# FFN quantiser step: added same-engine ordering tokens for the shared h, amax, shift and scaled-value buffers

A Trainium2 kernel in raw Bass for eight cores, reviewed for correctness before it was run.

## The reference

~~~python
import numpy as np
import jax
import jax.numpy as jnp
def _softmax(x, axis=-1):
    return jax.nn.softmax(x, axis=axis)
def _gelu(x):
    return jax.nn.gelu(x, approximate=True)
def _silu(x):
    return jax.nn.silu(x)
def _sigmoid(x):
    return jax.nn.sigmoid(x)
def _layernorm(x, axis=-1, eps=1e-5):
    m = jnp.mean(x, axis=axis, keepdims=True)
    v = jnp.var(x, axis=axis, keepdims=True)
    return (x - m) / jnp.sqrt(v + eps)
def _scatter_add(tgt, idx, src, axis=0):
    return tgt.at[idx].add(src)
def _segment_sum(src, seg, n):
    return jax.ops.segment_sum(src, seg, n)
kernel_name = 'mk_seq_preln_d1_jaxref_1024_4841b5'
def setup_inputs(seed: int = 0):
    np.random.seed(seed)
    _w = jnp.asarray
    def _L0_attn_setup():
        import jax, jax.numpy as jnp
        import numpy as np
        B, N, DIM = (4, 8192, 1024)
        H, DH, W = (16, 64, 128)
        INNER = H * DH
        key = jax.random.key(seed)
        k0, k1, k2, k3 = jax.random.split(key, 4)
        s = 0.02
        return {'x': jax.random.normal(k0, (B, N, DIM), jnp.float32), 'wq': jax.random.normal(k1, (DIM, INNER), jnp.float32) * s, 'wkv': jax.random.normal(k2, (DIM, 2 * INNER), jnp.float32) * s, 'wo': jax.random.normal(k3, (INNER, DIM), jnp.float32) * s, 'bo': jnp.zeros((DIM,), jnp.float32)}
    _L0_attn_in = _L0_attn_setup()
    def _L0_ffn_setup():
        import jax, jax.numpy as jnp
        import numpy as np
        BLOCK = 16
        _GRID = jnp.array([0.0, 0.5, 1.0, 1.5, 2.0, 3.0, 4.0, 6.0], dtype=jnp.float32)
        _MID = jnp.array([0.25, 0.75, 1.25, 1.75, 2.5, 3.5, 5.0], dtype=jnp.float32)
        def fp4_quant_dequant(x):
            shape = x.shape
            xb = x.reshape(shape[:-1] + (shape[-1] // BLOCK, BLOCK))
            scale = jnp.max(jnp.abs(xb), axis=-1, keepdims=True) / 6.0
            scale = jnp.maximum(scale, jnp.float32(1e-12))
            xn = xb / scale
            idx = jnp.searchsorted(_MID, jnp.abs(xn))
            q = _GRID[idx] * jnp.sign(xn) * scale
            return q.reshape(shape)
        def fp4_linear(x, w):
            xq = fp4_quant_dequant(x)
            wq = fp4_quant_dequant(w)
            return jnp.einsum('bsk,nk->bsn', xq, wq)
        key = jax.random.key(seed)
        k1, k2, k3, k4 = jax.random.split(key, 4)
        H, I = (1024, 2816)
        x = jax.random.normal(k1, (4, 4096, H), dtype=jnp.float32)
        w_gate = jax.random.normal(k2, (I, H), dtype=jnp.float32) * 0.02
        w_up = jax.random.normal(k3, (I, H), dtype=jnp.float32) * 0.02
        w_down = jax.random.normal(k4, (H, I), dtype=jnp.float32) * 0.02
        return {'x': x, 'w_gate': w_gate, 'w_up': w_up, 'w_down': w_down}
    _L0_ffn_in = _L0_ffn_setup()
    _d = {
        "L0_attn_x": _L0_attn_in["x"],
        "L0_attn_wq": _L0_attn_in["wq"],
        "L0_attn_wkv": _L0_attn_in["wkv"],
        "L0_attn_wo": _L0_attn_in["wo"],
        "L0_attn_bo": _L0_attn_in["bo"],
        "L0_ffn_w_gate": _L0_ffn_in["w_gate"],
        "L0_ffn_w_up": _L0_ffn_in["w_up"],
        "L0_ffn_w_down": _L0_ffn_in["w_down"],
    }
    _x0 = _d["L0_attn_x"]
    _d["L0_attn_x"] = jax.random.normal(jax.random.fold_in(jax.random.key(seed), 1), (32, 2048, 1024), dtype=_x0.dtype)
    del _x0
    return _d
def reference(L0_attn_x, L0_attn_wq, L0_attn_wkv, L0_attn_wo, L0_attn_bo, L0_ffn_w_gate, L0_ffn_w_up, L0_ffn_w_down):
    def _L0_attn_ref(x, wq, wkv, wo, bo):
        import jax, jax.numpy as jnp
        import numpy as np
        B, N, DIM = (4, 8192, 1024)
        H, DH, W = (16, 64, 128)
        INNER = H * DH
        b, n, _ = x.shape
        h, dh, w = (H, DH, W)
        scale = dh ** (-0.5)
        q = x @ wq
        k, v = jnp.split(x @ wkv, 2, axis=-1)
        def to_windows(t):
            t = t.reshape(b, n, h, dh).transpose(0, 2, 1, 3)
            return t.reshape(b * h, n // w, w, dh)
        qw, kw, vw = map(to_windows, (q, k, v))
        def add_prev_window(t):
            tp = jnp.pad(t, ((0, 0), (1, 0), (0, 0), (0, 0)))
            return jnp.concatenate([tp[:, :-1], tp[:, 1:]], axis=2)
        kw, vw = (add_prev_window(kw), add_prev_window(vw))
        sim = jnp.einsum('bwid,bwjd->bwij', qw, kw) * scale
        i, j = (w, 2 * w)
        causal = jnp.triu(jnp.ones((i, j), bool), j - i + 1)
        neg = -jnp.finfo(sim.dtype).max
        sim = jnp.where(causal, neg, sim)
        attn = jax.nn.softmax(sim, axis=-1)
        out = jnp.einsum('bwij,bwjd->bwid', attn, vw)
        out = out.reshape(b, h, n, dh).transpose(0, 2, 1, 3).reshape(b, n, h * dh)
        return out @ wo + bo
    def _L0_ffn_ref(x, w_gate, w_up, w_down):
        import jax, jax.numpy as jnp
        import numpy as np
        BLOCK = 16
        _GRID = jnp.array([0.0, 0.5, 1.0, 1.5, 2.0, 3.0, 4.0, 6.0], dtype=jnp.float32)
        _MID = jnp.array([0.25, 0.75, 1.25, 1.75, 2.5, 3.5, 5.0], dtype=jnp.float32)
        def fp4_quant_dequant(x):
            shape = x.shape
            xb = x.reshape(shape[:-1] + (shape[-1] // BLOCK, BLOCK))
            scale = jnp.max(jnp.abs(xb), axis=-1, keepdims=True) / 6.0
            scale = jnp.maximum(scale, jnp.float32(1e-12))
            xn = xb / scale
            idx = jnp.searchsorted(_MID, jnp.abs(xn))
            q = _GRID[idx] * jnp.sign(xn) * scale
            return q.reshape(shape)
        def fp4_linear(x, w):
            xq = fp4_quant_dequant(x)
            wq = fp4_quant_dequant(w)
            return jnp.einsum('bsk,nk->bsn', xq, wq)
        gate = fp4_linear(x, w_gate)
        y = fp4_linear(x, w_up)
        h = jax.nn.silu(gate) * y
        return fp4_linear(h, w_down)
    x = L0_attn_x
    x = x + _L0_attn_ref(_layernorm(x, axis=-1), L0_attn_wq, L0_attn_wkv, L0_attn_wo, L0_attn_bo)
    x = x + _L0_ffn_ref(_layernorm(x, axis=-1), L0_ffn_w_gate, L0_ffn_w_up, L0_ffn_w_down)
    return x
~~~

## The kernel before

This version failed with a data race:

~~~text
RaceCondition: Single-core race (core 0)
WRITE(far) without proper synchronization with prior op READ(far) which is DVE instruction #2034, but this WRITE is only synchronized with DVE instructions through #2031.
Prior Instruction I-9002 : DVE TensorScalarPtr out=[dt.float32@far_set:[[10848, 128], [1, 512]]] in=[dt.float32@far_set+4704:[[10848, 128], [1, 512]], -0.9999995231628418, dt.float32@far_set+3456:[[10848, 128], [1, 32], [0, 16]]] op0=AluOpType.mult reverse0=False op1=AluOpType.mult reverse1=False apply_transpose=False is_tensor_scalar_addr=False is_scalar_tensor_tensor=True is_tensor_tensor_scan=False negate_second_output=False  update:S[s_dve]++1
Current Instruction I-9005 : DVE TensorTensor wait:S[s_pe]>=1038 out=[dt.float32@far_set+4704:[[10848, 128], [1, 512]]] in=[dt.float32@far_set+3680:[[10848, 128], [1, 512]], dt.float32@ps_set+1024:[[4096, 128], [1, 512]]] op=AluOpType.mult  update:S[s_dve]++1
~~~

Parts that the change does not touch are left out, as marked.

~~~python
import numpy as np
import ml_dtypes
from contextlib import ExitStack
import concourse.bass as bass
import concourse.mybir as mybir
from concourse.bass_utils import run_bass_kernel_spmd
F32 = mybir.dt.float32
BF16 = mybir.dt.bfloat16
AF = mybir.ActivationFunctionType
ALU = mybir.AluOpType
AX = mybir.AxisListType
NCORES = 8
SEQ = 2048
DM = 1024
H = 16
W = 128
FI = 2816
CHUNK = 512
PAIRS = H // 2
CPS = SEQ // CHUNK
A_WQ = 0
A_WK = 8192
A_WV = 16384
A_WO = 24576
A_XNT = 32768
A_QZ = A_XNT + 2 * 4096
A_KR = A_QZ + 2 * 1024
A_VR = A_KR + 8 * 1024
VSLOTS = 9
A_VZ = A_VR + VSLOTS * 1040
A_P = A_VZ + 1040
A_PT = A_P + 4 * 1024
A_AO = A_PT + 4 * 1024
A_AOT = A_AO + 4 * 256
A_XN = A_AOT + 2 * 4096
A_JNK = A_XN + 2 * 1024
A_R = A_JNK + 1024
A_WOUT = A_R + 2 * 512
A_ZK = A_WOUT + 2 * 512
A_END = A_ZK + 128
WGQ = 0
WUQ = 22528
WDQ = 45056
F_XQT = 67584
F_XQ = F_XQT + 2 * 1024
F_HQ = F_XQ + 1024
F_HQT = F_HQ + 2 * FI
F_R = F_HQT + 2 * FI
F_JNK = F_R + 2 * 512
F_END = F_JNK + 1024
NBF = max(A_END, F_END)
Q_V = 0
Q_W = 1024
Q_S = 2048
Q_AM = 3072
Q_SC = Q_AM + 128
Q_RC = Q_SC + 256
LN = Q_RC + 128
NM = LN + 64
RS = NM + 16
EXPO = RS + 8
OV = EXPO + 8
B_XL = OV
B_XR = B_XL + 2 * 1024
B_WX = B_XR + 2 * 1024
B_BO = B_WX + 2 * 512
G_SG = OV
G_H = G_SG + 1024
G_HX = G_H + 1024
G_X1 = G_HX + 1024
G_XR = G_X1 + 2 * 1024
NF32 = max(B_BO + 1024, G_XR + 2 * 1024)
PS_D = 0
PS_AV = 1024
PS_S = 2048
LO_C = 1.15 * 4194304.0
SQ_K = float(np.sqrt(0.18 * 4194304.0))
SHRINK = -(1.0 - 2.0 ** -21)
SLICES = [(j * 512, min(512, FI - j * 512)) for j in range((FI + 511) // 512)]
NS = len(SLICES)
DOWN_K = [0, 0, 6, 6, 5, 5]
ENGS = ("sync", "scalar", "vector", "tensor", "gpsimd")
class Sem:
    def __init__(self, nc, es, name):
        self.h = es.enter_context(nc.semaphore(name))
# ... lines 86 to 102 left out
class Line:
# ... lines 104 to 106 left out
    def step(self, fn, after=()):
# ... lines 108 to 110 left out
        def run(e):
            held = need[-1:] if inline else []
            for s, k in need[:len(need) - len(held)]:
                e.wait_ge(s.h, k)
# ... lines 115 to 132 left out
    def fresh(self, after):
        need = []
        for tok in after:
            if tok is not None and self.passed.get(tok[0].name, 0) < tok[1]:
                self.passed[tok[0].name] = tok[1]
                need.append(tok)
        return need
class Core:
    def __init__(self, nc, es):
        self.nc, self.es = nc, es
        self.prog = Prog(nc)
        self.pe = Line(self.prog, "tensor", Sem(nc, es, "s_pe"), False)
        self.act = Line(self.prog, "scalar", Sem(nc, es, "s_act"), True)
        self.dve = Line(self.prog, "vector", Sem(nc, es, "s_dve"), True)
        self.pool = Line(self.prog, "gpsimd", Sem(nc, es, "s_pool"), False)
        self.sp = Line(self.prog, "sync", Sem(nc, es, "s_sp"), False)
        self.lines = (self.pe, self.act, self.dve, self.pool, self.sp)
        self.slots = []
        self.bfar = es.enter_context(nc.sbuf_tensor("bfar", [128, NBF], BF16))
        self.far = es.enter_context(nc.sbuf_tensor("far", [128, NF32], F32))
        self.ps = es.enter_context(nc.psum_tensor("ps", [128, 4096], F32))
        self.mask = es.enter_context(nc.sbuf_tensor("mask_sb", [W, W], BF16))
        self.ident = es.enter_context(nc.sbuf_tensor("ident_sb", [W, W], BF16))
# ... lines 156 to 170 left out
class Quant:
# ... lines 172 to 175 left out
    def amax(self, g, src, nw, after):
        c, nb = self.c, nw // 16
        self.tmp[g] = c.dve.step(lambda e: e.tensor_reduce(
            out=c.f(Q_AM + (g % 3) * 32, [[1, nb], [1, 1]]), in_=src,
            axis=AX.X, op=ALU.max, apply_absolute_value=True), after)
    def scale(self, g, nw):
        c, nb = self.c, nw // 16
        self.tmp[g] = c.dve.step(lambda e: e.tensor_scalar(
            out=c.f(Q_SC + (g % 3) * 32, [[1, nb]]), in0=c.f(Q_AM + (g % 3) * 32, [[1, nb]]),
            scalar1=1.0 / 6.0, scalar2=1e-12, op0=ALU.mult, op1=ALU.max), [self.tmp[g]])
    def recip(self, g, nw):
        c, nb = self.c, nw // 16
# ... lines 188 to 219 left out
def ln_scalars(c, base, col, n, stats):
# ... lines 221 to 224 left out
    tok = c.pool.step(lambda e: e.tensor_scalar(
        out=nm, in0=sm, scalar1=-1.0 / DM, scalar2=None, op0=ALU.mult), stats)
    tok = c.pool.step(lambda e: e.tensor_tensor(out=t1, in0=nm, in1=nm, op=ALU.mult), [tok])
    tok2 = c.pool.step(lambda e: e.tensor_scalar(
        out=ve, in0=ssq, scalar1=1.0 / DM, scalar2=None, op0=ALU.mult), [])
    tok = c.pool.step(lambda e: e.tensor_tensor(out=ve, in0=ve, in1=t1, op=ALU.subtract),
                      [tok, tok2])
    tok = c.pool.step(lambda e: e.tensor_scalar(
        out=ve, in0=ve, scalar1=0.0, scalar2=1e-5, op0=ALU.max, op1=ALU.add), [tok])
    tok = c.pool.step(lambda e: e.tensor_tensor(out=rstd, in0=ve, in1=half, op=ALU.pow), [tok])
    tok = c.pool.step(lambda e: e.tensor_tensor(out=t1, in0=rstd, in1=rstd, op=ALU.mult), [tok])
# ... lines 236 to 241 left out
def attention(c, d, n_tok):
# ... lines 243 to 262 left out
    def xl(T, at=0):
        base = B_XR + (T - 2) * DM if T in (2, 3) else B_XL + (T % 2) * DM
        return c.f(base, [[1, DM]])
    def load_x(T):
        sem = s_x[T] if T in (2, 3) else s_x[T % 2]
        free = t_xn.get(T - 4 if T in (4, 5) else T - 2) if T >= 4 else None
        t_x[T] = sp.dma(lambda e: e.dma_start(
            out=xl(T), in_=d["x"][T * 128:(T + 1) * 128, :]), sem, [free])
# ... lines 271 to 328 left out
    def turn_x_pe(T):
        t, col = T % 4, PS_S + (T % 2) * 1024
        def fn(e):
            for k in range(8):
                ins = e.matmul(c.p(col + k * 128, [[1, 128]]),
                               c.b(A_XN + (T % 2) * DM + k * 128, [[1, 128]]), c.ident[:],
                               start=True, stop=True)
            return ins
        tok = pe.step(fn, [t_ident, t_xnt.get(T - 2), t_xn[T]])
        t_xnt[T] = dve.step(lambda e: e.tensor_copy(
            out=c.b(A_XNT + t * 128, [[512, 8], [1, 128]]),
            in_=c.p(col, [[128, 8], [1, 128]])), [tok])
    bank_free = [None, None]
    count = [0]
    def group(lhs, rhs, after):
# ... lines 344 to 385 left out
    def evac_v(T, half, bank, col, tok):
        after = T - VSLOTS + 1
        old = t_av[(after // 4 * 8 + 7, after % 4 // 2)] if after > 0 else None
        t_ve[(T, half)] = bank_free[bank] = act.step(lambda e: e.activation(
            out=c.b(A_VR + (T % VSLOTS) * 1040 + half * 520, [[65, 8], [1, 64]]),
# ... lines 391 to 405 left out
    def load_xr(T):
        t_xr[T] = sp.dma(lambda e: e.dma_start(
            out=c.f(B_XR + (T % 2) * DM, [[1, DM]]),
            in_=d["x"][T * 128:(T + 1) * 128, :]), s_xr[T % 2],
            [t_x1[T - 2] if T >= 2 else t_xn[T + 2]])
    def add_bo(T):
        xr = c.f(B_XR + (T % 2) * DM, [[1, DM]])
        t_xb[T] = pool.step(lambda e: e.tensor_tensor(
            out=xr, in0=xr, in1=c.f(B_BO, [[1, DM]]), op=ALU.add), [t_bo, t_xr[T]])
    def order(n, w):
        swapped = w == 0 and (n // 8) % CPS != 0 and (n // 8) % 2 == 0
        return (128, 0) if swapped else (0, 128)
    def scores(n, hf):
        cc, p = n // 8, n % 8
        kb = A_KR + p * 1024
        qb = A_QZ + (n % 2) * 1024
        def fn(e):
            for wi in range(2):
# ... lines 424 to 426 left out
                for j in range(2):
                    lhs = c.b(qb + j * 512 + w * 128, [[1, 128]])
                    out = col + j * 256
                    if w == 0 and cc % CPS == 0:
                        e.matmul(c.p(out, [[1, 128]]), lhs, c.b(A_ZK, [[1, 128]]),
                                 start=(j == 0), stop=False)
                        e.matmul(c.p(out + 128, [[1, 128]]), lhs, c.b(kb + here, [[1, 128]]),
                                 start=False, stop=False)
                    elif here == 0:
                        e.matmul(c.p(out, [[1, 256]]), lhs, c.b(kb, [[896, 2], [1, 128]]),
                                 start=(j == 0), stop=False)
                    else:
                        e.matmul(c.p(out, [[1, 256]]), lhs, c.b(kb + here - 128, [[1, 256]]),
                                 start=(j == 0), stop=False)
                ins = e.matmul(c.p(col + order(n, w)[1], [[256, 2], [1, 128]]), c.mask[:],
                               bass.AP(c.ident, 0, [[W, 128], [0, 2], [1, 128]]),
                               start=False, stop=True)
            return ins
        t_sim[(n, hf)] = pe.step(fn, [t_const, t_mask, t_ident, t_qe[n], t_ke[n],
                                      t_exp.get((n - 1, hf))])
    def rowmax(n, hf):
        s = (2 * n + hf) % 4
        t_max[(n, hf)] = dve.step(lambda e: e.tensor_reduce(
            out=c.f(NM + s * 4, [[1, 4], [1, 1]]),
            in_=c.p(PS_S + hf * 1024, [[256, 4], [1, 256]]),
            axis=AX.X, op=ALU.max, negate=True), [t_exp.get((n - 2, hf)), t_sim[(n, hf)]])
    def expo(n, hf, ks):
        s = (2 * n + hf) % 4
# ... lines 455 to 466 left out
    def weighted(n, hf):
# ... lines 468 to 473 left out
        def fn(e):
            for wi in range(2):
                w = 2 * hf + wi
                T = cc * 4 + w
                cur = A_VR + (T % VSLOTS) * 1040
                prev = A_VR + ((T - 1) % VSLOTS) * 1040
                if w == 0 and cc % CPS == 0:
                    prev = A_VZ
                at = order(n, w)
                for j in range(2):
# ... lines 484 to 486 left out
                    e.matmul(c.p(col + i * 65, [[1, 65]]), c.b(pt + at[0], [[1, 128]]),
                             c.b(prev + hcol, [[1, 65]]), start=True, stop=False)
                    ins = e.matmul(c.p(col + i * 65, [[1, 65]]), c.b(pt + at[1], [[1, 128]]),
                                   c.b(cur + hcol, [[1, 65]]), start=False, stop=True)
            return ins
        t_av[(n, hf)] = pe.step(fn, vtok + [t_norm.get((n - 1, hf)), t_pt[(n, hf)]])
# ... lines 493 to 523 left out
    def rounding():
        load_wx(0)
        load_wx(1)
        for g in range(len(jobs) + 1):
            cur, prev = g < len(jobs), g >= 1
            if cur:
                nw = jobs[g][4]
                src = c.f(B_WX + (g % 2) * 512, [[16, nw // 16], [1, 16]])
                q.amax(g, src, nw, [t_wx[g]])
                yield
            if prev:
                src_, dst, r0, at, pw, _ = jobs[g - 1]
                if squares:
# ... lines 537 to 539 left out
            if cur:
                q.scale(g, nw)
            if prev:
                q.round(g - 1, pw)
                yield
            if cur:
                q.recip(g, nw)
            if prev:
                so = (g - 1) % 2
                tok = q.put(g - 1, c.b(A_WOUT + so * 512, [[16, pw // 16], [1, 16]]), pw,
# ... lines 550 to 563 left out
    def fill(share):
        while done[0] < share * total and done[0] <= total + 8:
            done[0] += 1
            if next(passes, "end") == "end":
# ... lines 568 to 583 left out
            load_x(T + 4)
    for T in range(4):
        proj_v(T, 0)()
    later = proj_q(0)
    later()
    proj_k(0)
    for T in (4, 5):
        square_sum(T)
        plain_sum(T)
    scalars(4)
    for T in (4, 5):
        normalize(T)
        turn_x(T)
        load_x(T + 2)
    for T in (6, 7):
        square_sum(T)
        plain_sum(T)
    scalars(6)
    head = 0.03
    fill(head)
    for n in range(n_units + 1):
        cc, p = n // 8, n % 8
        live = n < n_units
        nxt = n + 1 < n_units
        more = live and cc + 1 < n_chunks
        base1, base2 = (cc + 1) * 4, (cc + 2) * 4
        ahead = live and base2 < n_tiles
        def upto(part):
            fill(head + (1 - head) * min(1.0, (n + part) / (n_units - 2)))
        extra = []
        if more and p in (0, 1, 4, 5):
            T = base1 + {0: 0, 1: 1, 4: 2, 5: 3}[p]
            extra = [(proj_v, T, 0), (proj_v, T, 1)]
        if live and p in (2, 3, 6, 7) and cc >= 1:
            T = base1 - 8 + {2: 0, 3: 1, 6: 2, 7: 3}[p]
            extra = [(proj_o, T, 0), (proj_o, T, 1)]
        if p in (2, 3) and cc == 0:
            extra = [(proj_v, 2 * p - 4, 1), (proj_v, 2 * p - 3, 1)]
        first = second = None
        if ahead and p in (2, 3, 6, 7):
            T = base2 + {2: 0, 3: 1, 6: 2, 7: 3}[p]
            first, second = (lambda T=T: square_sum(T)), (lambda T=T: plain_sum(T))
        if ahead and p in (4, 5):
            first = lambda T=base2 + p - 4: normalize(T)
        if more and p in (0, 1):
            first = lambda T=base1 + 2 + p: normalize(T)
        if live:
            scores(n, 0)
            rowmax(n, 0)
        if nxt:
            later = proj_q(n + 1)
        flush()
        upto(0.2)
        if live:
            expo(n, 0, (0, 1))
        if nxt:
            later()
        if n >= 1:
            weighted(n - 1, 0)
            divide(n - 1, 0)
        if live:
            expo(n, 0, (2, 3))
            turn_p(n, 0)
        if n >= 1:
            turn_ao(n - 1, 0)
        if first:
            first()
        upto(0.4)
        if nxt:
            proj_k(n + 1)
        if live:
            scores(n, 1)
            rowmax(n, 1)
        flush()
        later = None
        if extra:
            later = extra[0][0](*extra[0][1:])
        upto(0.6)
        if live:
            expo(n, 1, (0, 1))
        if later:
            later()
        if n >= 1:
            weighted(n - 1, 1)
            divide(n - 1, 1)
        if live:
            expo(n, 1, (2, 3))
            turn_p(n, 1)
        if n >= 1:
            turn_ao(n - 1, 1)
        upto(0.8)
        if extra:
            later = extra[1][0](*extra[1][1:])
            if later:
                later()
        if second:
            second()
        if more and p in (0, 1):
            turn_x(base1 + 2 + p)
        if ahead and p in (0, 1):
            load_x(base2 + p)
        if ahead and p in (4, 5):
            load_x(base2 + p - 2)
        if ahead and p in (3, 7):
            scalars(base2 + (0 if p == 3 else 2))
        if ahead and p == 7:
            turn_x(base2)
            turn_x(base2 + 1)
        if live and p in (0, 1, 4, 5) and cc >= 1:
            T = base1 - 8 + {0: 0, 1: 1, 4: 2, 5: 3}[p]
            load_xr(T)
            add_bo(T)
        upto(1.0)
    fill(2.0)
    for T in range(n_tiles - 4, n_tiles):
        load_xr(T)
        add_bo(T)
        for half in range(2):
            proj_o(T, half)
def ffn(c, d, n_tiles):
    pe, act, dve, pool, sp = c.pe, c.act, c.dve, c.pool, c.sp
    s_wg = c.ring("f_wg", NS)
    s_wu = c.ring("f_wu", NS)
    s_wd = c.ring("f_wd", NS)
    s_xqt = c.ring("f_xqt", 2)
    s_hqt = c.ring("f_hqt", 2)
    s_x1 = c.ring("f_x1", 2)
    s_xr = c.ring("f_xr", 2)
    s_out = c.ring("f_out", 2)
    t_wg, t_wu, t_wd = {}, {}, {}
    t_x1, t_stat, t_lnp, t_app = {}, {}, {}, {}
    t_xqt, t_hqt, t_xr, t_out = {}, {}, {}, {}
    t_gate, t_up, t_down = {}, {}, {}
    t_silu, t_h, t_res = {}, {}, {}
    def load_w(j):
        ns, nw = SLICES[j]
        t_wg[j] = sp.dma(lambda e: e.dma_start_transpose(
            out=c.b(WGQ + ns, [[FI, 8], [1, nw]]), in_=d["wgqs"][ns:ns + nw, :]), s_wg[j])
        t_wu[j] = sp.dma(lambda e: e.dma_start_transpose(
            out=c.b(WUQ + ns, [[FI, 8], [1, nw]]), in_=d["wuqs"][ns:ns + nw, :]), s_wu[j])
    def load_wd(j):
        lo = sum(DOWN_K[:j])
        nk = DOWN_K[j]
        t_wd[j] = sp.dma(lambda e: e.dma_start_transpose(
            out=c.b(WDQ + lo * DM, [[DM, nk], [1, DM]]),
            in_=d["wdqs"][:, lo * 128:(lo + nk) * 128]), s_wd[j])
    def load_x1(t):
        t_x1[t] = sp.dma(lambda e: e.dma_start(
            out=c.f(G_X1 + (t % 2) * DM, [[1, DM]]),
            in_=d["x1s"][t * 128:(t + 1) * 128, :]), s_x1[t % 2], [t_app.get((t - 2, 1))])
    def stats(t):
        x1 = c.f(G_X1 + (t % 2) * DM, [[1, DM]])
        tok = act.step(lambda e: e.activation(
            out=c.b(F_JNK, [[1, DM]]), in_=x1, func=AF.Square,
            accum_out=c.f(LN + 8 + t % 2, [[1, 1]])), [t_lnp.get(t - 2), t_stat.get(t - 1), t_x1[t]])
        t_stat[t] = act.step(lambda e: e.activation(
            out=c.b(F_JNK, [[1, DM]]), in_=x1, func=AF.Copy,
            accum_out=c.f(LN + t % 2, [[1, 1]])), [tok])
    def scalars(t):
        t_lnp[t] = ln_scalars(c, LN, t % 2, 1, [t_app.get((t - 2, 1)), t_stat[t]])
    def turn_xq(t):
        t_xqt[t] = sp.dma(lambda e: e.dma_start_transpose(
            out=c.b(F_XQT + (t % 2) * DM, [[128, 8], [1, 128]]),
            in_=c.b(F_XQ, [[1, DM]])), s_xqt[t % 2],
            [t_up.get((t - 2, NS - 1)), done_q[("x", t, 1)]])
    def turn_hq(t):
        sl = t % 2
        t_hqt[t] = sp.dma(lambda e: e.dma_start_transpose(
            out=c.b(F_HQT + sl * FI, [[128, 22], [1, 128]]),
            in_=c.b(F_HQ + sl * FI, [[1, FI]])), s_hqt[sl],
            [t_down.get(t - 2), done_q[("h", t, NS - 1)]])
    def load_xr(t):
        t_xr[t] = sp.dma(lambda e: e.dma_start(
            out=c.f(G_XR + (t % 2) * DM, [[1, DM]]),
            in_=d["x1s"][t * 128:(t + 1) * 128, :]), s_xr[t % 2], [t_out.get(t - 2)])
    def proj(t, j, woff, wtok, col, after):
        ns, nw = SLICES[j]
        xo = F_XQT + (t % 2) * DM
        def fn(e):
            for k in range(8):
                ins = e.matmul(c.p(col, [[1, nw]]), c.b(xo + k * 128, [[1, 128]]),
                               c.b(woff + k * FI + ns, [[1, nw]]),
                               start=(k == 0), stop=(k == 7))
            return ins
        return pe.step(fn, [wtok[j], t_xqt[t]] + list(after))
    def down(t, j):
        lo = sum(DOWN_K[:j])
        col = 3072
        ho = F_HQT + (t % 2) * FI
        def fn(e):
            for k in range(lo, lo + DOWN_K[j]):
                for half in range(2):
                    ins = e.matmul(c.p(col + half * 512, [[1, 512]]),
                                   c.b(ho + k * 128, [[1, 128]]),
                                   c.b(WDQ + k * DM + half * 512, [[1, 512]]),
                                   start=(k == 0), stop=(k == 21))
            return ins
        t_down[t] = pe.step(fn, [t_wd[j], t_hqt[t], t_res.get(t - 1)])
    done_v, done_r, done_sq, done_q = {}, {}, {}, {}
    pairs = []
    def width(sl):
        return SLICES[sl[2]][1] if sl[0] == "h" else 512
    def source(sl, i, nw, blocked):
        base = (G_H if sl[0] == "h" else G_HX) + i * 512
        return c.f(base, [[16, nw // 16], [1, 16]] if blocked else [[1, nw]])
    def gate_up(t, j):
        nw = SLICES[j][1]
        i = t * NS + j
        t_gate[i] = proj(t, j, WGQ, t_wg, (i % 2) * 512, [t_silu.get(i - 2)])
        t_silu[i] = act.step(lambda e: e.activation(
            out=c.f(G_SG + (i % 2) * 512, [[1, nw]]), in_=c.p((i % 2) * 512, [[1, nw]]),
            func=AF.Silu), [t_h.get(i - 2), t_gate[i]])
        t_up[(t, j)] = proj(t, j, WUQ, t_wu, 1024 + (i % 4) * 512, [t_h.get(i - 4)])
    def apply_ln(t):
        for j in range(2):
            t_app[(t, j)] = act.step(lambda e, j=j: e.activation(
                out=c.f(G_HX + j * 512, [[1, 512]]),
                in_=c.f(G_X1 + (t % 2) * DM + j * 512, [[1, 512]]),
                func=AF.Identity, bias=c.f(LN + 24 + t % 2, [[1, 1]]),
                scale=c.f(LN + 16 + t % 2, [[1, 1]])), [done_v.get(("x", t - 1, j)), t_lnp[t]])
    def squares():
        for i, sl in enumerate(pairs[-1]):
            nw = width(sl)
            done_sq[sl] = act.step(lambda e, i=i, nw=nw: e.activation(
                out=c.f(Q_W + i * 512, [[1, nw]]), in_=c.f(Q_V + i * 512, [[1, nw]]),
                func=AF.Square, scale=SQ_K),
                [done_r.get(pairs[-2][i]) if len(pairs) > 1 else None, done_v[sl]])
    def step(pair):
        k = len(pairs)
        prev = pairs[-1] if pairs else ()
        am, sc, rc = Q_AM + (k % 2) * 64, Q_SC + (k % 4) * 64, Q_RC + (k % 2) * 64
        nbs = [width(sl) // 16 for sl in pair]
        tok = {}
        for i, sl in enumerate(pair):
            kind, t, j = sl
            if kind == "h":
                n, nw = t * NS + j, width(sl)
                t_h[n] = tok[i] = dve.step(lambda e, n=n, i=i, nw=nw, sl=sl: e.tensor_tensor(
                    out=source(sl, i, nw, False), in0=c.f(G_SG + (n % 2) * 512, [[1, nw]]),
                    in1=c.p(1024 + (n % 4) * 512, [[1, nw]]), op=ALU.mult),
                    [t_silu[n], t_up[(t, j)]])
            else:
                tok[i] = t_app[(t, j)]
        for i, sl in enumerate(pair):
            tok[i] = dve.step(lambda e, i=i, sl=sl: e.tensor_reduce(
                out=c.f(am + i * 32, [[1, nbs[i]], [1, 1]]),
                in_=source(sl, i, nbs[i] * 16, True),
                axis=AX.X, op=ALU.max, apply_absolute_value=True), [tok[i]])
        if pair:
            nb = sum(nbs)
            last = done_q.get(pairs[-4][-1]) if k >= 4 else None
            tok_s = dve.step(lambda e: e.tensor_scalar(
                out=c.f(sc, [[1, nb]]), in0=c.f(am, [[1, nb]]), scalar1=1.0 / 6.0,
                scalar2=1e-12, op0=ALU.mult, op1=ALU.max), [last, tok[0], tok[1]])
            tok_r = dve.step(lambda e: e.reciprocal(
                out=c.f(rc, [[1, nb]]), in_=c.f(sc, [[1, nb]])), [tok_s])
        shifted = {}
        for i, sl in enumerate(prev):
            nw = width(sl)
            shifted[i] = dve.step(lambda e, i=i, nw=nw: e.scalar_tensor_tensor(
                out=c.f(Q_S + i * 512, [[1, nw]]), in0=c.f(Q_W + i * 512, [[1, nw]]),
                scalar=LO_C, in1=c.f(Q_V + i * 512, [[1, nw]]), op0=ALU.add, op1=ALU.add),
                [done_sq[sl]])
        for i, sl in enumerate(prev):
            nw = width(sl)
            free = done_q.get(pairs[-2][i]) if k >= 2 else None
            done_r[sl] = dve.step(lambda e, i=i, nw=nw: e.scalar_tensor_tensor(
                out=c.b(F_R + i * 512, [[1, nw]]), in0=c.f(Q_W + i * 512, [[1, nw]]),
                scalar=LO_C, in1=c.f(Q_S + i * 512, [[1, nw]]), op0=ALU.add, op1=ALU.subtract),
                [free, shifted[i]])
        for i, sl in enumerate(pair):
            done_v[sl] = dve.step(lambda e, i=i, sl=sl: e.scalar_tensor_tensor(
                out=c.f(Q_V + i * 512, [[16, nbs[i]], [1, 16]]),
                in0=source(sl, i, nbs[i] * 16, True), scalar=SHRINK,
                in1=c.f(rc + i * 32, [[1, nbs[i]], [0, 16]]), op0=ALU.mult, op1=ALU.mult),
                [done_sq.get(prev[i]) if prev else None, tok_r])
        for i, sl in enumerate(prev):
            kind, t, j = sl
            pb = width(sl) // 16
            psc = Q_SC + ((k - 1) % 4) * 64 + i * 32
            if kind == "h":
                dst, held = F_HQ + (t % 2) * FI + j * 512, t_hqt.get(t - 2)
            else:
                dst, held = F_XQ + j * 512, t_xqt.get(t - 1)
            done_q[sl] = pool.step(lambda e, i=i, dst=dst, psc=psc, pb=pb: e.tensor_tensor(
                out=c.b(dst, [[16, pb], [1, 16]]), in0=c.b(F_R + i * 512, [[16, pb], [1, 16]]),
                in1=c.f(psc, [[1, pb], [0, 16]]), op=ALU.mult),
                [held, done_r[prev[-1]], done_v[pair[-1]] if pair else None])
        if prev:
            kind, t, j = prev[-1]
            if kind == "x":
                turn_xq(t)
            elif j == NS - 1:
                turn_hq(t)
        pairs.append(tuple(pair))
    def residual(t):
        sl = t % 2
        xr = c.f(G_XR + sl * DM, [[1, DM]])
        t_res[t] = dve.step(lambda e: e.tensor_tensor(
            out=xr, in0=xr, in1=c.p(3072, [[1, DM]]), op=ALU.add), [t_xr[t], t_down[t]])
        t_out[t] = pool.dma(lambda e: e.dma_start(
            out=d["out"][t * 128:(t + 1) * 128, :], in_=xr), s_out[sl], [t_res[t]])
    def x_pair(t):
        return (("x", t, 0), ("x", t, 1))
    load_x1(0)
    load_x1(1)
    for j in range(NS):
        load_w(j)
    for t in range(2):
        stats(t)
        scalars(t)
    apply_ln(0)
    step(x_pair(0))
    load_x1(2)
    stats(2)
    scalars(2)
    squares()
    apply_ln(1)
    step(x_pair(1))
    load_x1(3)
    for t in range(n_tiles + 3):
        if 0 <= t - 2 < n_tiles:
            load_xr(t - 2)
        live = t < n_tiles
        back = 0 <= t - 2 < n_tiles
        if live:
            gate_up(t, 0)
            gate_up(t, 1)
        if t - 3 >= 0:
            residual(t - 3)
        if t <= n_tiles:
            squares()
            step((("h", t, 0), ("h", t, 1)) if live else ())
        if t + 2 < n_tiles:
            apply_ln(t + 2)
            if t + 4 < n_tiles:
                load_x1(t + 4)
        if t + 3 < n_tiles:
            stats(t + 3)
            scalars(t + 3)
        if live:
            gate_up(t, 2)
        if t == 0:
            for k in range(2, NS):
                load_wd(k)
        if back:
            down(t - 2, 2)
        if t + 2 < n_tiles:
            squares()
            step(x_pair(t + 2))
        if live:
            gate_up(t, 3)
        if back:
            down(t - 2, 3)
        if live:
            squares()
            step((("h", t, 2), ("h", t, 3)))
        for j in (4, 5):
            if live:
                gate_up(t, j)
            if back:
                down(t - 2, j)
        if live:
            squares()
            step((("h", t, 4), ("h", t, 5)))
    pool.hold([(s, s.n) for s in s_out])
def build_program(n_seq):
    n_tok = n_seq * SEQ
    nc = bass.Bass("TRN2", target_bir_lowering=False)
    d = {}
    for name, shape in (("x", [n_tok, DM]), ("wq", [DM, DM]), ("wkv", [DM, 2 * DM]),
                        ("wo", [DM, DM]), ("bo", [1, DM]), ("wgate", [FI, DM]),
                        ("wup", [FI, DM]), ("wdown", [DM, FI])):
        d[name] = nc.dram_tensor(name, shape, F32, kind="ExternalInput").ap()
    d["mask"] = nc.dram_tensor("mask01", [W, W], BF16, kind="ExternalInput").ap()
    d["ident"] = nc.dram_tensor("ident", [W, W], BF16, kind="ExternalInput").ap()
    d["out"] = nc.dram_tensor("out", [n_tok, DM], F32, kind="ExternalOutput").ap()
    d["x1s"] = nc.dram_tensor("x1s", [n_tok, DM], F32).ap()
    d["wgqs"] = nc.dram_tensor("wgqs", [FI, DM], BF16).ap()
    d["wuqs"] = nc.dram_tensor("wuqs", [FI, DM], BF16).ap()
    d["wdqs"] = nc.dram_tensor("wdqs", [DM, FI], BF16).ap()
    with ExitStack() as es:
        c = Core(nc, es)
        attention(c, d, n_tok)
        c.fence()
        ffn(c, d, n_tok // 128)
        c.fence()
        c.prog.emit()
    return nc
def _mask01():
    jc = np.arange(W)[:, None]
    i = np.arange(W)[None, :]
    return np.where(i >= jc, 0.0, -30000.0).astype(ml_dtypes.bfloat16)
def _ident():
    return np.eye(W, dtype=ml_dtypes.bfloat16)
def kernel(L0_attn_x, L0_attn_wq, L0_attn_wkv, L0_attn_wo, L0_attn_bo,
           L0_ffn_w_gate, L0_ffn_w_up, L0_ffn_w_down):
    x = np.ascontiguousarray(np.asarray(L0_attn_x, dtype=np.float32))
    B, N, D = x.shape
    n_seq = B // NCORES
    shards = x.reshape(NCORES, n_seq * N, D)
    wq = np.ascontiguousarray(np.asarray(L0_attn_wq, dtype=np.float32))
    wkv = np.ascontiguousarray(np.asarray(L0_attn_wkv, dtype=np.float32))
    wo = np.ascontiguousarray(np.asarray(L0_attn_wo, dtype=np.float32))
    bo = np.ascontiguousarray(
        np.asarray(L0_attn_bo, dtype=np.float32)).reshape(1, DM)
    wg = np.ascontiguousarray(np.asarray(L0_ffn_w_gate, dtype=np.float32))
    wu = np.ascontiguousarray(np.asarray(L0_ffn_w_up, dtype=np.float32))
    wd = np.ascontiguousarray(np.asarray(L0_ffn_w_down, dtype=np.float32))
    m01 = _mask01()
    idn = _ident()
    nc = build_program(n_seq)
    in_maps = [{"x": shards[i], "wq": wq, "wkv": wkv, "wo": wo, "bo": bo,
                "wgate": wg, "wup": wu, "wdown": wd, "mask01": m01,
                "ident": idn}
               for i in range(NCORES)]
    res = run_bass_kernel_spmd(nc, in_maps, core_ids=list(range(NCORES)))
    out = np.concatenate([np.asarray(r["out"]) for r in res.results], axis=0)
    return out.reshape(B, N, D).astype(np.float32)
~~~

## The change

The race detector treats two VectorE instructions as unordered unless a semaphore wait or an explicit drain separates them, and it stopped on a write to the h buffer over an earlier read. The change gives four reused buffers of `step` the token of their last VectorE reader or, for Q_AM, of a later VectorE instruction: `free_h` for G_H, `free_am` for Q_AM, the previous `done_r` for Q_S, and `shifted` for Q_V. The pipelining and arithmetic are unchanged; only waits are added.

~~~diff
--- before.py
+++ after.py
@@ -780,8 +780,9 @@
             return ins
         t_down[t] = pe.step(fn, [t_wd[j], t_hqt[t], t_res.get(t - 1)])
     done_v, done_r, done_sq, done_q = {}, {}, {}, {}
     pairs = []
+    free_h = [None, None]
     def width(sl):
         return SLICES[sl[2]][1] if sl[0] == "h" else 512
     def source(sl, i, nw, blocked):
         base = (G_H if sl[0] == "h" else G_HX) + i * 512
@@ -812,24 +813,25 @@
         k = len(pairs)
         prev = pairs[-1] if pairs else ()
         am, sc, rc = Q_AM + (k % 2) * 64, Q_SC + (k % 4) * 64, Q_RC + (k % 2) * 64
         nbs = [width(sl) // 16 for sl in pair]
+        free_am = done_v.get(pairs[-2][-1]) if k >= 2 and pairs[-2] else None
         tok = {}
         for i, sl in enumerate(pair):
             kind, t, j = sl
             if kind == "h":
                 n, nw = t * NS + j, width(sl)
                 t_h[n] = tok[i] = dve.step(lambda e, n=n, i=i, nw=nw, sl=sl: e.tensor_tensor(
                     out=source(sl, i, nw, False), in0=c.f(G_SG + (n % 2) * 512, [[1, nw]]),
                     in1=c.p(1024 + (n % 4) * 512, [[1, nw]]), op=ALU.mult),
-                    [t_silu[n], t_up[(t, j)]])
+                    [free_h[i], t_silu[n], t_up[(t, j)]])
             else:
                 tok[i] = t_app[(t, j)]
         for i, sl in enumerate(pair):
             tok[i] = dve.step(lambda e, i=i, sl=sl: e.tensor_reduce(
                 out=c.f(am + i * 32, [[1, nbs[i]], [1, 1]]),
                 in_=source(sl, i, nbs[i] * 16, True),
-                axis=AX.X, op=ALU.max, apply_absolute_value=True), [tok[i]])
+                axis=AX.X, op=ALU.max, apply_absolute_value=True), [free_am, tok[i]])
         if pair:
             nb = sum(nbs)
             last = done_q.get(pairs[-4][-1]) if k >= 4 else None
             tok_s = dve.step(lambda e: e.tensor_scalar(
@@ -842,9 +844,9 @@
             nw = width(sl)
             shifted[i] = dve.step(lambda e, i=i, nw=nw: e.scalar_tensor_tensor(
                 out=c.f(Q_S + i * 512, [[1, nw]]), in0=c.f(Q_W + i * 512, [[1, nw]]),
                 scalar=LO_C, in1=c.f(Q_V + i * 512, [[1, nw]]), op0=ALU.add, op1=ALU.add),
-                [done_sq[sl]])
+                [done_r.get(pairs[-2][i]) if k >= 2 else None, done_sq[sl]])
         for i, sl in enumerate(prev):
             nw = width(sl)
             free = done_q.get(pairs[-2][i]) if k >= 2 else None
             done_r[sl] = dve.step(lambda e, i=i, nw=nw: e.scalar_tensor_tensor(
@@ -855,9 +857,11 @@
             done_v[sl] = dve.step(lambda e, i=i, sl=sl: e.scalar_tensor_tensor(
                 out=c.f(Q_V + i * 512, [[16, nbs[i]], [1, 16]]),
                 in0=source(sl, i, nbs[i] * 16, True), scalar=SHRINK,
                 in1=c.f(rc + i * 32, [[1, nbs[i]], [0, 16]]), op0=ALU.mult, op1=ALU.mult),
-                [done_sq.get(prev[i]) if prev else None, tok_r])
+                [done_sq.get(prev[i]) if prev else None, shifted.get(i), tok_r])
+            if sl[0] == "h":
+                free_h[i] = done_v[sl]
         for i, sl in enumerate(prev):
             kind, t, j = sl
             pb = width(sl) // 16
             psc = Q_SC + ((k - 1) % 4) * 64 + i * 32
~~~

## The check

The check is the build for the chip, then a run in the instruction-level simulator with its race detector on. The run must end, and the outputs must be finite and agree with the reference within bounds. The ways it can end:

A. it passes
B. a data race: two accesses to the same memory (SBUF, PSUM or DRAM) that nothing orders, a PSUM bank conflict among them
C. a semaphore race: a wait that different increments can meet, or an increment or clear that is not ordered with a wait and can change what the wait sees
D. deadlock or hang: instructions wait on each other for ever, whether the build finds the cycle, the simulator stops, or the run times out
E. NaN or inf turns up in an output or on the way
F. wrong values: finite, but they differ from the reference by more than the check allows
G. a read of memory that was never written or still holds another tile's data, or an access out of bounds
H. the build refuses the kernel: no space, an operand or instruction that the hardware rules do not allow, or a check of the builder such as low-precision accumulation
I. the chip stops the program with an error

## The review, before the run

Pairs run in the order k=0 x0, 1 x1, 2 h(0,0/1), 3 x2, 4 h(0,2/3), 5 h(0,4/5), 6 h(1,0/1), 7 x3, and so on. The old report matches k=5: `t_h` for (0,4) writes G_H (column 4704) over the k=4 `done_v` read, with VectorE waited only through the second `shifted`.

**VectorE buffers in `step`, checked and found ordered**
- G_H: `free_h[i]` is the last h-pair `done_v` of that slot, which follows both amax reads.
- Q_AM, two slots: `free_am` is the last `done_v` of pair k-2, later than its `tok_s` read.
- Q_RC, two slots: `tok_r` names only `tok_s`, but `free_am` was already waited on this line. Both k-2 `done_v` readers are therefore covered.
- Q_SC, four slots: `done_q.get(pairs[-4][-1])` covers the Pool reader and, through it, the k-4 `tok_r`.
- Q_S: `done_r.get(pairs[-2][i])` covers the last reader.
- Q_V: `done_sq.get(prev[i])` covers ScalarE's read and the earlier write. `shifted.get(i)` covers this step's read.
- Q_W: `squares` waits for `done_r` of pair k-2.
- F_R: `done_r` waits for `done_q` of pair k-2.
- The narrow slice (j=5, 256 columns) leaves no part of a slot outside these chains.

**PSUM**
- Gate banks wait for `t_silu.get(i - 2)`, up banks for `t_h.get(i - 4)`, and the down banks for `t_res.get(t - 1)`. Each token exists when it is looked up, and each 512-column tile is one bank.

**Other DMA-fed buffers**
- G_X1: `t_app.get((t - 2, 1))` is set just before `load_x1(t + 4)` in the loop.
- F_HQT: `turn_hq(t)` is called in trip t+1, after `down(t-2, 5)` set `t_down[t-2]` in trip t.
- G_XR: `t_out` of two tiles earlier exists by then.
- F_XQ and F_HQ: `held` is the transpose that last read them.

**Least trusted place: F_XQT, two slots, in `turn_xq`**
- The transpose writes `c.b(F_XQT + (t % 2) * DM, ...)` and lists `t_up.get((t - 2, NS - 1))` as its guard against PE's reads. The list is evaluated when `turn_xq` is called.
- Tile 2's x pair is step k=3. Its `done_q` and `turn_xq(2)` are issued inside k=4, `step((("h", t, 2), ("h", t, 3)))` of trip 0.
- `for j in (4, 5): ... gate_up(t, j)` comes after that line. `t_up[(0, 5)]` therefore does not exist yet, `.get` returns None, and `fresh` drops it.
- What remains is `done_q[("x", 2, 1)]`. That Pool op waits for `done_v` of h(0,3), whose chain reaches PE only through `t_up[(0, 3)]`. ScalarE's side of the chain ends at the squares of x2, before `silu(0,4)`.
- No earlier SP wait in the FFN reaches a later PE instruction.
- The four projections gate(0,4), up(0,4), gate(0,5) and up(0,5) read slot 0 through `xo = F_XQT + (t % 2) * DM`. They wait for `t_xqt[0]`, not for anything that holds tile 2's write back.
- The DMA write and those PE reads are thus unordered. If PE has already finished, the detector still sees a write with no path from the reads. If PE is late, it multiplies the wrong tile's activations.
- The same lookup misses in every trip with `t + 2 < n_tiles`.
- The old run stopped at `t_h` for (0,4), immediately after `done_v` of h(0,3). The two Pool products and the transpose came later, so that run could not have shown this conflict.

**Remaining classes**
- Deadlock: every added token belongs to an earlier VectorE instruction, so no cycle arises.
- Numerics, shapes and operands are untouched. The earlier version built and ran past attention into the FFN.
- Semaphore counts: each added wait targets a value already scheduled on `s_dve`.

A 5%, B 88%, C 1%, D 1%, E 0.5%, F 3%, G 0.5%, H 0.5%, I 0.5%

Forecast: B

## The result

The version failed with a data race.

~~~text
RaceCondition: Single-core race (core 0)
WRITE(bfar) without proper synchronization with prior op READ(bfar) which is PE instruction #7865, but this WRITE is only synchronized with PE instructions through #7840. The current op is SDMA packets on HWDGE queue of SP (qSPDynamicHW) engines 0,1,2,3,4,5,6,7,8,9,10,11,12,13,14,15 (#861 on engine 0).
Prior Instruction I-22652 :  PE Matmult out=[dt.float32@ps_set+1536:[[4096, 128], [1, 256]]] in=[dt.bfloat16@bfar_set+25088:[[84256, 128], [1, 256]], dt.bfloat16@bfar_set+67584:[[84256, 128], [1, 128]]] start_tensor_calc=True stop_tensor_calc=False tile_size=(128, 128) tile_position=(0, 0) 
Current Instruction I-1916 :  SP DmaTransposeAnt out=[dt.bfloat16@bfar_set+67584:[[84256, 128], [128, 8], [1, 128]]] in=[dt.bfloat16@bfar_set+69632:[[84256, 128], [1, 1024]]] tile_src_rows=16 tile_src_cols=128  update:S[f_xqt0]+=16
~~~

## The repair

A later version passed the same check. Against the failing version:

~~~diff
--- before.py
+++ after.py
@@ -36,24 +36,23 @@
 A_JNK = A_XN + 2 * 1024
 A_R = A_JNK + 1024
 A_WOUT = A_R + 2 * 512
 A_ZK = A_WOUT + 2 * 512
 A_END = A_ZK + 128
 WGQ = 0
 WUQ = 22528
 WDQ = 45056
 F_XQT = 67584
-F_XQ = F_XQT + 2 * 1024
+F_XQ = F_XQT + 3 * 1024
 F_HQ = F_XQ + 1024
 F_HQT = F_HQ + 2 * FI
 F_R = F_HQT + 2 * FI
-F_JNK = F_R + 2 * 512
-F_END = F_JNK + 1024
+F_END = F_R + 2 * 512
 NBF = max(A_END, F_END)
 Q_V = 0
 Q_W = 1024
 Q_S = 2048
 Q_AM = 3072
 Q_SC = Q_AM + 128
 Q_RC = Q_SC + 256
 LN = Q_RC + 128
 NM = LN + 64
@@ -699,19 +698,19 @@
         load_xr(T)
         add_bo(T)
         for half in range(2):
             proj_o(T, half)
 def ffn(c, d, n_tiles):
     pe, act, dve, pool, sp = c.pe, c.act, c.dve, c.pool, c.sp
     s_wg = c.ring("f_wg", NS)
     s_wu = c.ring("f_wu", NS)
     s_wd = c.ring("f_wd", NS)
-    s_xqt = c.ring("f_xqt", 2)
+    s_xqt = c.ring("f_xqt", 3)
     s_hqt = c.ring("f_hqt", 2)
     s_x1 = c.ring("f_x1", 2)
     s_xr = c.ring("f_xr", 2)
     s_out = c.ring("f_out", 2)
     t_wg, t_wu, t_wd = {}, {}, {}
     t_x1, t_stat, t_lnp, t_app = {}, {}, {}, {}
     t_xqt, t_hqt, t_xr, t_out = {}, {}, {}, {}
     t_gate, t_up, t_down = {}, {}, {}
     t_silu, t_h, t_res = {}, {}, {}
@@ -727,44 +726,46 @@
         t_wd[j] = sp.dma(lambda e: e.dma_start_transpose(
             out=c.b(WDQ + lo * DM, [[DM, nk], [1, DM]]),
             in_=d["wdqs"][:, lo * 128:(lo + nk) * 128]), s_wd[j])
     def load_x1(t):
         t_x1[t] = sp.dma(lambda e: e.dma_start(
             out=c.f(G_X1 + (t % 2) * DM, [[1, DM]]),
             in_=d["x1s"][t * 128:(t + 1) * 128, :]), s_x1[t % 2], [t_app.get((t - 2, 1))])
     def stats(t):
         x1 = c.f(G_X1 + (t % 2) * DM, [[1, DM]])
+        dump = c.f(G_HX, [[1, DM]])
         tok = act.step(lambda e: e.activation(
-            out=c.b(F_JNK, [[1, DM]]), in_=x1, func=AF.Square,
-            accum_out=c.f(LN + 8 + t % 2, [[1, 1]])), [t_lnp.get(t - 2), t_stat.get(t - 1), t_x1[t]])
-        t_stat[t] = act.step(lambda e: e.activation(
-            out=c.b(F_JNK, [[1, DM]]), in_=x1, func=AF.Copy,
+            out=dump, in_=x1, func=AF.Square,
+            accum_out=c.f(LN + 8 + t % 2, [[1, 1]])),
+            [t_lnp.get(t - 2), hx_free[0], t_stat.get(t - 1), t_x1[t]])
+        hx_free[0] = t_stat[t] = act.step(lambda e: e.activation(
+            out=dump, in_=x1, func=AF.Copy,
             accum_out=c.f(LN + t % 2, [[1, 1]])), [tok])
     def scalars(t):
         t_lnp[t] = ln_scalars(c, LN, t % 2, 1, [t_app.get((t - 2, 1)), t_stat[t]])
     def turn_xq(t):
         t_xqt[t] = sp.dma(lambda e: e.dma_start_transpose(
-            out=c.b(F_XQT + (t % 2) * DM, [[128, 8], [1, 128]]),
-            in_=c.b(F_XQ, [[1, DM]])), s_xqt[t % 2],
-            [t_up.get((t - 2, NS - 1)), done_q[("x", t, 1)]])
+            out=c.b(F_XQT + (t % 3) * DM, [[128, 8], [1, 128]]),
+            in_=c.b(F_XQ, [[1, DM]])), s_xqt[t % 3],
+            [t_up.get((t - 3, NS - 1)), done_q[("x", t, 1)]])
     def turn_hq(t):
         sl = t % 2
         t_hqt[t] = sp.dma(lambda e: e.dma_start_transpose(
             out=c.b(F_HQT + sl * FI, [[128, 22], [1, 128]]),
             in_=c.b(F_HQ + sl * FI, [[1, FI]])), s_hqt[sl],
             [t_down.get(t - 2), done_q[("h", t, NS - 1)]])
     def load_xr(t):
         t_xr[t] = sp.dma(lambda e: e.dma_start(
             out=c.f(G_XR + (t % 2) * DM, [[1, DM]]),
             in_=d["x1s"][t * 128:(t + 1) * 128, :]), s_xr[t % 2], [t_out.get(t - 2)])
     def proj(t, j, woff, wtok, col, after):
         ns, nw = SLICES[j]
-        xo = F_XQT + (t % 2) * DM
+        xo = F_XQT + (t % 3) * DM
         def fn(e):
             for k in range(8):
                 ins = e.matmul(c.p(col, [[1, nw]]), c.b(xo + k * 128, [[1, 128]]),
                                c.b(woff + k * FI + ns, [[1, nw]]),
                                start=(k == 0), stop=(k == 7))
             return ins
         return pe.step(fn, [wtok[j], t_xqt[t]] + list(after))
     def down(t, j):
         lo = sum(DOWN_K[:j])
@@ -775,19 +776,19 @@
                 for half in range(2):
                     ins = e.matmul(c.p(col + half * 512, [[1, 512]]),
                                    c.b(ho + k * 128, [[1, 128]]),
                                    c.b(WDQ + k * DM + half * 512, [[1, 512]]),
                                    start=(k == 0), stop=(k == 21))
             return ins
         t_down[t] = pe.step(fn, [t_wd[j], t_hqt[t], t_res.get(t - 1)])
     done_v, done_r, done_sq, done_q = {}, {}, {}, {}
     pairs = []
-    free_h = [None, None]
+    free_h, hx_free = [None, None], [None]
     def width(sl):
         return SLICES[sl[2]][1] if sl[0] == "h" else 512
     def source(sl, i, nw, blocked):
         base = (G_H if sl[0] == "h" else G_HX) + i * 512
         return c.f(base, [[16, nw // 16], [1, 16]] if blocked else [[1, nw]])
     def gate_up(t, j):
         nw = SLICES[j][1]
         i = t * NS + j
         t_gate[i] = proj(t, j, WGQ, t_wg, (i % 2) * 512, [t_silu.get(i - 2)])
@@ -795,19 +796,19 @@
             out=c.f(G_SG + (i % 2) * 512, [[1, nw]]), in_=c.p((i % 2) * 512, [[1, nw]]),
             func=AF.Silu), [t_h.get(i - 2), t_gate[i]])
         t_up[(t, j)] = proj(t, j, WUQ, t_wu, 1024 + (i % 4) * 512, [t_h.get(i - 4)])
     def apply_ln(t):
         for j in range(2):
             t_app[(t, j)] = act.step(lambda e, j=j: e.activation(
                 out=c.f(G_HX + j * 512, [[1, 512]]),
                 in_=c.f(G_X1 + (t % 2) * DM + j * 512, [[1, 512]]),
                 func=AF.Identity, bias=c.f(LN + 24 + t % 2, [[1, 1]]),
-                scale=c.f(LN + 16 + t % 2, [[1, 1]])), [done_v.get(("x", t - 1, j)), t_lnp[t]])
+                scale=c.f(LN + 16 + t % 2, [[1, 1]])), [hx_free[0], t_lnp[t]])
     def squares():
         for i, sl in enumerate(pairs[-1]):
             nw = width(sl)
             done_sq[sl] = act.step(lambda e, i=i, nw=nw: e.activation(
                 out=c.f(Q_W + i * 512, [[1, nw]]), in_=c.f(Q_V + i * 512, [[1, nw]]),
                 func=AF.Square, scale=SQ_K),
                 [done_r.get(pairs[-2][i]) if len(pairs) > 1 else None, done_v[sl]])
     def step(pair):
         k = len(pairs)
@@ -855,18 +856,20 @@
                 [free, shifted[i]])
         for i, sl in enumerate(pair):
             done_v[sl] = dve.step(lambda e, i=i, sl=sl: e.scalar_tensor_tensor(
                 out=c.f(Q_V + i * 512, [[16, nbs[i]], [1, 16]]),
                 in0=source(sl, i, nbs[i] * 16, True), scalar=SHRINK,
                 in1=c.f(rc + i * 32, [[1, nbs[i]], [0, 16]]), op0=ALU.mult, op1=ALU.mult),
                 [done_sq.get(prev[i]) if prev else None, shifted.get(i), tok_r])
             if sl[0] == "h":
                 free_h[i] = done_v[sl]
+            else:
+                hx_free[0] = done_v[sl]
         for i, sl in enumerate(prev):
             kind, t, j = sl
             pb = width(sl) // 16
             psc = Q_SC + ((k - 1) % 4) * 64 + i * 32
             if kind == "h":
                 dst, held = F_HQ + (t % 2) * FI + j * 512, t_hqt.get(t - 2)
             else:
                 dst, held = F_XQ + j * 512, t_xqt.get(t - 1)
             done_q[sl] = pool.step(lambda e, i=i, dst=dst, psc=psc, pb=pb: e.tensor_tensor(
@@ -912,25 +915,25 @@
         back = 0 <= t - 2 < n_tiles
         if live:
             gate_up(t, 0)
             gate_up(t, 1)
         if t - 3 >= 0:
             residual(t - 3)
         if t <= n_tiles:
             squares()
             step((("h", t, 0), ("h", t, 1)) if live else ())
+        if t + 3 < n_tiles:
+            stats(t + 3)
+            scalars(t + 3)
         if t + 2 < n_tiles:
             apply_ln(t + 2)
             if t + 4 < n_tiles:
                 load_x1(t + 4)
-        if t + 3 < n_tiles:
-            stats(t + 3)
-            scalars(t + 3)
         if live:
             gate_up(t, 2)
         if t == 0:
             for k in range(2, NS):
                 load_wd(k)
         if back:
             down(t - 2, 2)
         if t + 2 < n_tiles:
             squares()
~~~

## Which parts matter

Each of these was run through the same check:

- only the part of the repair at lines 45 to 45 (from `F_XQ = F_XQT + 2 * 1024`) of the failing version: was refused by the build ("AssertionError: ran out of SBUF while allocating tensor far (dt.float32[128, 10848]); need 43392B, have 42848B (base=186496, top=229344) /   line 999, in kernel: nc = build_program(n_seq) /   line 970, in build_program: c = Core(nc, es)")
- only the part of the repair at lines 761 to 784 (from `xo = F_XQT + (t % 2) * DM`) of the failing version: failed with a data race, as before
- only the part of the repair at lines 921 to 927 (from `if t + 2 < n_tiles:`) of the failing version: failed with a data race, as before
- the repair without its part at lines 49 to 708 (from `F_JNK = F_R + 2 * 512`) of the failing version: was refused by the build ("AssertionError: ran out of SBUF while allocating tensor far (dt.float32[128, 10848]); need 43392B, have 42848B (base=186496, top=229344) /   line 1003, in kernel: nc = build_program(n_seq) /   line 974, in build_program: c = Core(nc, es)")
- the repair without its part at lines 804 to 864 (from `scale=c.f(LN + 16 + t % 2, [[1, 1]])), [done_v.get(("x", t - 1, j)), t`) of the failing version: failed with a data race ("RaceCondition: Single-core race (core 0) / WRITE(far) without proper synchronization with prior op WRITE(far) which is Activation instruction #1740, but this WRITE is only synchronized with Activation instructions through #1739. / Prior Instruction I-4706 : ACT Activation wait:S[s_act]>=1739 out=[dt.float32@far_set+5728:[[10848, 128], [1, 1024]], dt.float32@far_set+3585:[[10848, 128], [1, 1]]] in=[dt.float32@far_set+7776:[[10848, 128], [1, 1024]], 0, 1, 0] func=ActivationFunctionType.Copy  update:S[s_act]++1")
- the repair without its part at lines 921 to 927 (from `if t + 2 < n_tiles:`) of the failing version: failed with a data race ("RaceCondition: Single-core race (core 0) / WRITE(far) without proper synchronization with prior op WRITE(far) which is Activation instruction #1753, but this WRITE is only synchronized with Activation instructions through #1748. / Prior Instruction I-4723 : ACT Activation wait:S[s_pool]>=449 out=[dt.float32@far_set+5728:[[10848, 128], [1, 512]]] in=[dt.float32@far_set+6752:[[10848, 128], [1, 512]], dt.float32@far_set+3608:[[10848, 128], [1, 1]], dt.float32@far_set+3600:[[10848, 128], [1, 1]], 0] func=ActivationFunctionType.Identity  update:S[s_act]++1")

## Why

**The fault.** `turn_xq` writes one of two slots and protects it with a token from two tiles earlier:

`out=c.b(F_XQT + (t % 2) * DM, [[128, 8], [1, 128]])`
`[t_up.get((t - 2, NS - 1)), done_q[("x", t, 1)]]`

The list is built when `turn_xq` is called. Pairs run x0, x1, h(0,0/1), x2, h(0,2/3), so `turn_xq(2)` is called inside `step((("h", t, 2), ("h", t, 3)))` of trip 0. The loop `for j in (4, 5):` with `gate_up(t, j)` comes after it. `t_up[(0, 5)]` is not in the dictionary yet, `.get` returns None, and `fresh` skips None.

Only `done_q[("x", 2, 1)]` is left. That Pool product waits for `done_v` of h(0,3), which descends from `t_h` of h(0,3), and that waits for `t_up[(0, 3)]`. PE is therefore known only up to the end of up(0,3).

**The message.**
- Output column 1536 is 1024 + 512, an up bank with `i % 4` = 1.
- The moving operand is at 25088 = `WUQ` + 2560, so j = 5 and k = 0, with 256 columns.
- The stationary operand is at 67584, which is slot 0.
- The write goes to 67584 from 69632 (`F_XQ`) and raises `f_xqt0`.

Gate(0,4), up(0,4) and gate(0,5) are 24 matmuls. From #7840 to #7865 is exactly those 24 plus the first matmul of up(0,5), with no `down` matmuls between, as in trip 0.

The two `turn_xq` lines were already in the earlier version, whose run stopped at an earlier VectorE race. The added VectorE tokens neither cause nor cure this conflict.

**The cure.** The repair uses three slots: `F_XQ = F_XQT + 3 * 1024`, `c.ring("f_xqt", 3)`, `t % 3` in `turn_xq` and in `xo`, and `t_up.get((t - 3, NS - 1))`. `turn_xq(t)` is called in trip t-2, while `t_up[(t - 3, 5)]` is set in trip t-3. The token exists and the wait is real, so this removes the hazard and does not merely hide it.

**Lines that make room.** The third slot adds 1024 columns. `F_END` goes from 83968 to 84992, past `A_END` at 84256, so `bfar` grows by 736 columns, or 1472 B. The part run with only the `F_XQ` line was refused 544 B short. Dropping `F_JNK` brings `F_END` back to 83968. The repair without the part starting at `F_JNK` was refused with the same shortfall.

**Lines that follow from that.** The `stats` dump moves into `G_HX`, which `apply_ln` writes and VectorE reads.
- `hx_free` makes each ScalarE write wait for the last dump or VectorE read; `t_app` still orders VectorE's read after `apply_ln`. Without the part at lines 804 to 864, a race appears against the Copy dump.
- `stats(t + 3)` now precedes `apply_ln(t + 2)`. In the old order the dump could land on the normalised row before `step` read it. Without the move, a race appears against the Identity activation.

These lines do not address the PE conflict. The move alone, and the `xo` part alone, still raced.

**Not settled.** No run isolates the `turn_xq` lines or the ring size. The three-slot explanation rests on the passing repair and on the order of the code. Moving the x pair after `gate_up(t, 5)` might also serve (not run).

## On a chip

Harm is possible on a chip: if PE is late, tile 2's transpose overwrites slot 0 while tile 0's last projections still read it, and gate and up can come out wrong. This rests on the code and on the Trainium skill's "Trainium Architecture — The Big Picture", which says the engines run in parallel and synchronise only through semaphores. The tool names the matmul as the prior operation, so that read came first in this run, and no chip run is shown.

## The review in hindsight

The review was right in letter, place and mechanism. The deciding step was to ask whether the guard token existed at the moment of lookup: "`t_up[(0, 5)]` therefore does not exist yet, `.get` returns None, and `fresh` drops it."

It then followed the one remaining token back to PE and found that it "reaches PE only through `t_up[(0, 3)]`". The tool's #7840 agrees with that by count, and the reported read is the last of the four projections it listed. It also gave a reason why the earlier run did not show the conflict: that run stopped first. The VectorE chains it judged ordered raised no report, and the waits the change added stand in the version that passed. The runs show no real flaw.

## What to carry to other kernels

Where dependencies are tokens looked up with `.get`, check that the producing call comes earlier in program order than the lookup, because a missing token silently becomes no wait. When work for tile t+2 is issued before tile t's last reads are emitted, two slots cannot be guarded this way; consider a further slot or a later issue, and check the new guard again. Each race report here shows one conflict, so after repairing it, trace the buffers used after that point. When a slot is added, recount the memory, and if a scratch area is folded into a live buffer to pay for it, order every user of that buffer.
